# A change to a kernel

A Trainium2 kernel in raw Bass. Each change is traced through the code before it is run; then its result is given, and at the end why.

## The inputs

From the reference program:

~~~python
kernel_name = 'mk_macaron_d1_jaxref_r4_a3cb0b'
~~~

The reference program's inputs, by name, type and shape:

~~~text
L0_attn_x: float32 [2, 2048, 256]
L0_attn_Wq: float32 [256, 256]
L0_attn_bq: float32 [256]
L0_attn_Wk: float32 [256, 1024]
L0_attn_bk: float32 [1024]
L0_attn_Wv: float32 [256, 1024]
L0_attn_bv: float32 [1024]
L0_attn_Wo: float32 [1024, 256]
L0_attn_bo: float32 [256]
L0_attn_Wc: float32 [16, 64]
L0_ffn_W_r: float32 [256, 256]
L0_ffn_W_k: float32 [256, 256]
L0_ffn_W_v: float32 [256, 256]
L0_ffn_mu_r: float32 [256]
L0_ffn_mu_k: float32 [256]
~~~

## The kernel

This version passes the check below. Parts that the changes do not touch are left out, as marked.

~~~python
import concourse.bass as bass
# ... lines 2 to 9 stand in the diff
    BATCH = qk_scratch.shape[0]
    T = x.shape[0] // BATCH
    KT = C // P
    CH = 512
    NCH = T // CH
    BPC = CH // P
    NBLK = T // P
    HEADS, LAT = 16, 64
    HD = C // HEADS
    PAIRS = HEADS // 2
    PRODUCTS = ((0, 0), (0, 1), (0, 2), (1, 0), (1, 1), (2, 0))
    QROWS = len(PRODUCTS) * HD + 1
    SCALE = LAT ** -0.5
# ... lines 23 to 27 left out
    for c in range(NCH):
        UNITS += [(c, j, 0, False) for j in range(BPC * c)]
        UNITS += [(c, BPC * c + i, P * i, True) for i in range(BPC)]
    NU = len(UNITS)
# ... lines 32 to 34 left out
    NDIAG = NCH * BPC
    NP_BUF = 4
    PV_LAG = 3
    GROUPS = NCH // 2
    assert NU % NP_BUF == 0 and NU % 2 == 0
    ctx = ExitStack()
# ... lines 41 to 54 stand in the diff
        ones = sb("ones", [P, 32])
        head_rows = sb("head_rows", [P, KT, HEADS], bf16)
        eps_half = sb("eps_half", [P, BPC])
        tri = sb("tri", [P, P])
        x_sb = sb("x_sb", [P, NBLK, C])
        slots = sb("slots", [P, PAIRS, NBLK * P])
        stats = sb("stats", [P, 2, BPC, 6])
        mv = sb("mv", [P, 2, BPC, 2])
        rstd = sb("rstd", [P, 2, BPC])
        kmax4, kmax, over = sb("kmax4", [HEADS, NCH]), sb("kmax", [HEADS, 1]), sb("over", [HEADS, 1])
# ... lines 65 to 74 stand in the diff
            flat = t[:].rearrange("p a b -> p (a b)")[:, 2 * k:2 * (k + n)].bitcast(fp32)
            return flat.rearrange("p (a b) -> p a b", a=shape[0])
        W = CH * KT
        xn = [view(qs[0], i * W, W, (BPC, C)) for i in range(2)]
        x_r = [view(qs[1], i * W, W, (KT, CH)) for i in range(2)]
        x_k = [view(ks[0], i * W, W, (KT, CH)) for i in range(2)]
        diff = view(ks[1], 0, W, (KT, CH))
# ... lines 82 to 104 stand in the diff
        dve_step, waited = sem("dve_step"), sem("waited")
        stats_ready, rstd_ready, xn_ready = sem("stats_ready"), sem("rstd_ready"), sem("xn_ready")
        pool_step = sem("pool_step")
        xnt_made, xnt_copied = sem("xnt_made"), sem("xnt_copied")
        mixed = sem("mixed")
        gate_made, gate_ready = sem("gate_made"), sem("gate_ready")
        k_made, k_relu, kact_ready = sem("k_made"), sem("k_relu"), sem("kact_ready")
        ffn_made, ffn_read, ffn_added = sem("ffn_made"), sem("ffn_read"), sem("ffn_added")
        q_made, kp_made, v_made = sem("q_made"), sem("kp_made"), sem("v_made")
        q_copied, kp_copied, squares = sem("q_copied"), sem("kp_copied"), sem("squares")
        rounded = sem("rounded")
        v_stored, q_split, k_split = sem("v_stored"), sem("q_split"), sem("k_split")
        q_saved, k_saved = sem("q_saved"), sem("k_saved")
        norms_made, norms_read = sem("norms_made"), sem("norms_read")
        bound_inputs, bound_ready, shift_ready, shift_saved = (
            sem("bound_inputs"), sem("bound_ready"), sem("shift_ready"), sem("shift_saved"))
        over_ready, over_counted, flag_ready = sem("over_ready"), sem("over_counted"), sem("flag_ready")
        pair_loaded = [sem(f"pair_loaded{i}") for i in range(2)]
        ones_rows = sem("ones_rows")
        scored, exped, masked, summed, valued = sem("scored"), sem("exped"), sem("masked"), sem("summed"), sem("valued")
        y_copied, den_made, den_copied = sem("y_copied"), sem("den_made"), sem("den_copied")
        den_sent, den_back, rden_made, rden_sent, rden_back = (
            sem("den_sent"), sem("den_back"), sem("rden_made"), sem("rden_sent"), sem("rden_back"))
        y_scaled, bo_added, o_made, o_added = sem("y_scaled"), sem("bo_added"), sem("o_made"), sem("o_added")
        g_loaded, g_scored, g_read, g_max, g_sent, g_step = (
# ... lines 130 to 135 stand in the diff
            return b * FFN_TURNS + (w * NCH + c)
        def the_pair_before(pp):
            return nc.s_assert_within(pp * 2 - 1, 0, PAIRS - 1,
                                      skip_runtime_bounds_check_because="the first turn is left out")
        def wait_alone(eng, s, count):
            eng.wait_ge(s, count)
            eng.sem_inc(waited, 1)
        G_TURNS, G_STEPS = 2 * NBLK, 4
        g_part = sb("g_part", [P, NCH + 1])
        g_diag = probs[0][:, 0, 0:P]
        g_top = sb("g_top", [P, 1])
        g_shift = sb("g_shift", [P, 2, NBLK], bf16)
        def g_turn(b, p, i):
            return (b * PAIRS + p) * G_TURNS + i
        O_BANKS = 6
# ... lines 151 to 153 left out
        def _(sp):
            for s, n in ((q_saved, 16), (k_saved, 16), (g_sent, 16), (den_sent, 48)):
                sp.sem_inc(s, n)
            def load_x0(c):
                rows = x[c * CH:(c + 1) * CH, :].rearrange("(n p) c -> p n c", p=P)
                sp.dma_start(x_sb[:, c * BPC:(c + 1) * BPC, :], rows).then_inc(x_loaded[c], 16)
            load_x0(0)
            sp.dma_start(wk_raw, wk_t).then_inc(wk_loaded, 16)
            sp.dma_start(b_k_raw[:], bk).then_inc(wk_loaded, 16)
            sp.wait_ge(wc_zeroed, 1)
            for i in range(2):
                sp.dma_start(wc_pair[i * LAT:(i + 1) * LAT, i * HD:(i + 1) * HD], wc_t).then_inc(wc_loaded, 16)
# ... lines 166 to 187 stand in the diff
                for g in range(GROUPS):
                    sp.wait_ge(den_copied, n * GROUPS + (2 + g + 1))
                    sp.dma_start(den_scratch[g], den[0:P:32, g, :]).then_inc(den_sent, 16)
                sp.wait_ge(den_sent, n * (16 * GROUPS) + (16 * GROUPS + 48))
                sp.dma_start(den_c[:], den_scratch.rearrange("g r (a c) -> (g r a) c", c=2 * T // P)).then_inc(den_back, 16)
                sp.wait_ge(rden_made, n + 1)
                sp.dma_start(rden_scratch.rearrange("g r (a c) -> (g r a) c", c=2 * T // P), rden_c[:]).then_inc(rden_sent, 16)
                sp.wait_ge(rden_sent, n * 16 + 16)
                sp.wait_ge(y_scaled, n + 1)
                for h in range(2):
                    src = rden_scratch.rearrange("g (c h) n -> h (g c) n", h=2)[h:h + 1]
                    sp.dma_start(rden[h * LAT:(h + 1) * LAT, :, :],
                                 src.to_broadcast([LAT, NCH, CH])).then_inc(rden_back, 16)
            def load_x(row, c):
                rows = x[bass.ds(row * T + c * CH, CH), :].rearrange("(n p) c -> p n c", p=P)
                sp.dma_start(x_sb[:, c * BPC:(c + 1) * BPC, :], rows).then_inc(x_loaded[c], 16)
            with sp.Fori(0, BATCH) as b:
                for c in range(NCH):
                    for what, parts, split, saved in ((0, q_parts, q_split, q_saved), (1, k_parts, k_split, k_saved)):
                        sp.wait_ge(split, b * NCH + (c + 1))
                        dst = qk_scratch[b, what, :, :, c * CH:(c + 1) * CH].rearrange("s (f p) t -> p (s f) t", p=P)
                        sp.dma_start(dst, parts.rearrange("p s f t -> p (s f) t")).then_inc(saved, 16)
                sp.wait_ge(shift_ready, b + 1)
                sp.dma_start(shift_scratch[b], shift).then_inc(shift_saved, 16)
# ... lines 212 to 216 left out
                general = sp.value_load(flag[0:1, 0:1], min_val=0, max_val=HEADS)
                with sp.If(general > 0):
                    with sp.Fori(0, PAIRS) as p:
                        for s, (qp, kp) in enumerate(PRODUCTS):
# ... lines 221 to 224 left out
                        dst = shift_scratch[b, bass.ds(p * 2, 2), :].rearrange("h (n p) -> p h n", p=P)
                        with nc.allow_non_contiguous_dma(reason="a column of maxima becomes a row"):
                            sp.dma_start(dst, g_shift[:]).then_inc(g_sent, 16)
                        wait_alone(sp, g_sent, (b * PAIRS + p) * 16 + 32)
# ... lines 229 to 238 stand in the diff
                        wait_alone(sp, valued, n * NU + (NU + NP_BUF))
                        with sp.If(pp < PAIRS // 2 - 1):
                            later = nc.s_assert_within(pp * 2 + (par + 2), 0, PAIRS - 1,
# ... lines 242 to 247 stand in the diff
                    sp.dma_start(rows, x_sb[:, c * BPC:(c + 1) * BPC, :]).then_inc(out_stored[c], 16)
                    wait_alone(sp, out_stored[c], b * 16 + 16)
                    with sp.If(b < BATCH - 1):
                        row = nc.s_assert_within(b + 1, 0, BATCH - 1,
# ... lines 252 to 257 stand in the diff
            def transposes(b, st, c):
                pe.wait_ge(xn_ready, ln(b, st, c) + 1)
                pe.wait_ge(xnt_copied, ln(b, st, c) + 1)
                for ft in range(KT):
                    for i in range(BPC):
                        last = nc.tensor.transpose(pa[:, ft, i * P:(i + 1) * P], xn[c % 2][:, i, ft * P:(ft + 1) * P],
                                                   ident[:])
                last.then_inc(xnt_made, 1)
            def ffn(b, w):
                for c in range(NCH):
                    if w == 1 and c == NCH - 1:
                        with pe.If(b < BATCH - 1):
# ... lines 270 to 272 left out
                    if w == 1 and c == 0:
                        pe.wait_ge(o_added, b * NBLK + NBLK)
                    for mt in range(KT):
                        for kt in range(KT):
                            last = mm(pb[:, mt, :], w_k[:, kt, mt * P:(mt + 1) * P], x_k[c % 2][:, kt, :],
                                      start=kt == 0, stop=kt == KT - 1)
                    last.then_inc(k_made, 1)
                    pe.wait_ge(gate_ready, ff(b, w, c) + 1)
                    for i in range(BPC):
                        for kt in range(KT):
                            last = mm(pc[:, i // 2, (i % 2) * C:(i % 2 + 1) * C], x_r[c % 2][:, kt, i * P:(i + 1) * P],
                                      w_r[:, kt, :], start=kt == 0, stop=kt == KT - 1)
                    last.then_inc(gate_made, 1)
# ... lines 286 to 289 left out
                    elif c == NCH - 1:
                        with pe.If(b < BATCH - 1):
# ... lines 292 to 294 left out
                    for i in range(BPC):
                        for kt in range(KT):
                            last = mm(pd[:, i // 2, (i % 2) * C:(i % 2 + 1) * C], kact[c % 2][:, kt, i * P:(i + 1) * P],
# ... lines 298 to 309 stand in the diff
                    turn = b * NCH + c
                    pe.wait_ge(xnt_copied, ln(b, 1, c) + 1 + 1)
                    if c == 0:
                        pe.wait_ge(k_relu, ff(b, 0, NCH - 1) + 1 + 1)
# ... lines 314 to 326 stand in the diff
                        for i in range(2):
                            value_tile(b, 0, c, 2 * what + i)
                    pe.wait_ge(squares, turn * 2 + 2)
                    for what in range(2):
                        for ft in range(KT):
                            last = mm(pb[0:HEADS, what, :], head_rows[:, ft, :], sq[what][:, ft, :],
                                      start=ft == 0, stop=ft == KT - 1)
# ... lines 334 to 340 stand in the diff
                        pe.wait_ge(over_ready, b + 1)
                        wait_alone(pe, norms_read, (b + 1) * NCH)
                        mm(pb[0:1, 0, 0:1], over[:], ones[0:HEADS, 0:1], start=True, stop=True)\
                            .then_inc(over_counted, 1)
            def score(n, par, u):
                c, j, off, _ = UNITS[u]
                pe.wait_ge(exped, n * NU + (u + 1))
                for h in range(2):
                    last = mm(scores[u % 2][:, h, off:], ks[par][0:QROWS, h, j * P:(j + 1) * P],
                              qs[par][0:QROWS, h, c * CH + off:(c + 1) * CH], start=True, stop=True)
                last.then_inc(scored, 1)
            def value(n, par, u):
# ... lines 353 to 359 left out
                for h in range(2):
                    last = mm(pc[h * LAT:(h + 1) * LAT, c % 2, off:], vb[par][:, j, h * LAT:(h + 1) * LAT],
                              probs[u % NP_BUF][:, h, off:], start=u in FIRST, stop=u in LAST)
                last.then_inc(valued, 1)
            def denominators(n, g):
                last_unit = LAST[2 * g + 1]
                pe.wait_ge(summed, n * NU + (last_unit + NP_BUF + 1))
                pe.wait_ge(den_copied, n * GROUPS + (g + 1))
                for r in range(4):
                    last = mm(pd[32 * r:32 * (r + 1), g, :], ones[:], acc[2 * g + r // 2][:, r % 2, :],
                              start=True, stop=True)
                last.then_inc(den_made, 1)
            pe.wait_ge(ident_set, 1)
            pe.sem_inc(valued, NP_BUF)
            pe.sem_inc(den_made, GROUPS)
            pe.wait_ge(wk_loaded, 32)
            pe.wait_ge(wc_loaded, 32)
            for p in range(PAIRS):
                if p == PAIRS // 2:
                    transposes(0, 0, 0)
                for ct in range(KT):
                    mm(pc[:, ct, p * 2 * HD:(p + 1) * 2 * HD], wk_raw[:, p, ct * P:(ct + 1) * P], wc_pair[:],
                       start=True, stop=True)
            per = P // (2 * HD)
            for p in range(PAIRS):
                r = p % per
                last = mm(pb[32 * r:32 * (r + 1), 0, p // per:p // per + 1], wc_pair[:], b_k_raw[:, p:p + 1],
                          start=True, stop=True)
            last.then_inc(kc_done, 1)
# ... lines 389 to 398 stand in the diff
                with pe.If(general > 0):
                    with pe.Fori(0, PAIRS) as p:
                        loads = len(PRODUCTS) * 32
                        wait_alone(pe, g_loaded, (b * PAIRS + p) * loads + loads)
                        for i in range(G_TURNS):
                            h, blk = divmod(i, NBLK)
                            pe.wait_ge(g_read, g_turn(b, p, i) + 1)
                            for k in range(blk // BPC + 1):
                                width = min(CH, (blk + 1) * P - k * CH)
                                last = mm(banks[k][:, 0:width], qs[0][0:QROWS - 1, h, blk * P:(blk + 1) * P],
                                          ks[0][0:QROWS - 1, h, k * CH:k * CH + width], start=True, stop=True)
                            last.then_inc(g_scored, 1)
# ... lines 411 to 414 left out
                def arrived(n_half, par):
                    pe.wait_ge(pair_loaded[par], n_half * LOADS + LOADS)
# ... lines 417 to 419 left out
                with pe.Fori(0, PAIRS // 2) as pp:
                    n0 = b * PAIRS + pp * 2
                    for v in range(2 * NU - PV_LAG):
# ... lines 423 to 427 left out
                        if v == 5:
                            with pe.If(pp > 0):
                                denominators(n0 - 1, GROUPS - 1)
                        if v % NU == LAST[1] + 2:
                            denominators(n0 + v // NU, 0)
                        if v == NU + 5:
                            denominators(n0, GROUPS - 1)
# ... lines 435 to 437 left out
                            value(n0 + 1, 1, NU - PV_LAG + k)
                            score(n0 + 2, 0, k)
                    with pe.Else():
# ... lines 441 to 446 stand in the diff
                for first in range(0, NBLK, O_BANKS):
                    blks = range(first, min(first + O_BANKS, NBLK))
                    for p in range(PAIRS):
                        if first == 0:
                            pe.wait_ge(y_scaled, b * PAIRS + (p + 1) + 1)
                        for blk in blks:
                            if p == 0 and first > 0:
                                pe.wait_ge(o_added, b * NBLK + (blk - O_BANKS + 1))
                            last = mm(banks[2 + blk % O_BANKS][:, 0:C], slots[:, p, blk * P:(blk + 1) * P],
                                      w_o[:, p, :], start=p == 0, stop=p == PAIRS - 1)
                            if p == PAIRS - 1:
                                last.then_inc(o_made, 1)
# ... lines 459 to 461 left out
        @block.scalar
        def _(act):
            A = nc.scalar.activation
# ... lines 465 to 472 stand in the diff
                        with act.If(b < BATCH - 1):
                            copy_xnt(b + 1, 0, 0)
                    act.wait_ge(k_made, ff(b, w, c) + 1)
                    if c >= 2:
                        act.wait_ge(ffn_made, ff(b, w, c - 1))
                    A(kact[c % 2][:], pb[:], ACT.Relu).then_inc(k_relu, 1)
                    act.wait_ge(k_relu, ff(b, w, c) + 1 + 1)
                    A(kact[c % 2][:], kact[c % 2][:], ACT.Square).then_inc(kact_ready, 1)
# ... lines 481 to 483 left out
                    A(gate[c % 2].rearrange("p (a b) c -> p a (b c)", a=2), pc[:], ACT.Sigmoid).then_inc(gate_ready, 1)
# ... lines 485 to 491 left out
            def y_copy(n, p, c):
                act.wait_ge(valued, n * NU + (LAST[c] + NP_BUF + 1))
                dst = slots[:, bass.ds(p, 1), c * CH:(c + 1) * CH].rearrange("p o n -> p (o n)")
                A(dst, pc[:, c % 2, :], ACT.Copy).then_inc(y_copied, 1)
            def den_copy(n, g):
                act.wait_ge(den_made, n * GROUPS + (g + GROUPS + 1))
                act.wait_ge(den_sent, n * (16 * GROUPS) + 48)
                A(den[:, g, :], pd[:, g, :], ACT.Copy).then_inc(den_copied, 1)
            for s in (xnt_copied, gate_ready, k_relu):
# ... lines 501 to 504 left out
            copy_xnt(0, 0, 0)
            act.wait_ge(kc_done, 1)
            A(w_kc[:], pc[:, :, 0:C], ACT.Copy).then_inc(kc_copied, 1)
# ... lines 508 to 516 stand in the diff
                            (pb, qf, b_q, q_made, q_copied, q_parts, q_saved),
                            (pc, kf, b_kc, kp_made, kp_copied, k_parts, k_saved))):
                        act.wait_ge(made, turn + 1)
                        if c > 0:
                            act.wait_ge((q_split, k_split)[what], turn)
                        for mt in range(KT):
                            last = A(dst[:, mt, :], src[:, mt, :], ACT.Identity, bias=bias[:, mt:mt + 1])
                        last.then_inc(copied, 1)
# ... lines 525 to 528 left out
                        A(high[:, 0], dst, ACT.Copy).then_inc(rounded, 1)
# ... lines 530 to 533 left out
                    for what, (src, copied) in enumerate(((qf, q_copied), (kf, kp_copied))):
                        act.wait_ge(copied, turn + 1)
                        A(sq[what], src, ACT.Square).then_inc(squares, 1)
# ... lines 537 to 539 left out
                A(qnorm, qnorm, ACT.Sqrt, scale=kmax[:, 0:1]).then_inc(bound_ready, 1)
                with act.Fori(0, PAIRS // 2) as pp:
                    n0 = b * PAIRS + pp * 2
                    for s in range(2 * NU):
                        par, u = divmod(s, NU)
# ... lines 545 to 571 left out
        def _(pool):
# ... lines 573 to 586 left out
            g.affine_select(out=hr, in_=hr, compare_op=ALU.is_ge, fill=0.0, base=0,
                            pattern=[[P, KT], [-HD, HEADS]], channel_multiplier=1).then_inc(pool_step, 1)
            pool.wait_ge(pool_step, 5)
            g.affine_select(out=hr, in_=hr, compare_op=ALU.is_ge, fill=0.0, base=HD - 1,
                            pattern=[[-P, KT], [HD, HEADS]], channel_multiplier=-1).then_inc(consts_set, 1)
            def ln_power(b, st, c):
                turn = ln(b, st, c)
                wait_alone(pool, stats_ready, turn + 1)
                g.tensor_scalar(rstd[:, c % 2, :], mv[:, c % 2, :, 1], EPS, None, ALU.add).then_inc(pool_step, 1)
                pool.wait_ge(pool_step, turn + 6)
# ... lines 597 to 608 stand in the diff
                wait_alone(pool, q_saved, b * (16 * NCH) + 16 * NCH + 16)
                wait_alone(pool, bo_added, (b + 1) * NBLK)
                for i in range(2):
                    g.memset(ks[i][QROWS - 1:QROWS, :, :], 1.0).then_inc(ones_rows, 1)
                    wait_alone(pool, ones_rows, b * 2 + (i + 1))
                def scale_y(n, p):
                    pool.wait_ge(rden_back, n * 32 + 32)
                    pool.wait_ge(y_copied, n * NCH + (NCH + 2))
                    y = slots[:, bass.ds(p, 1), :].rearrange("p o n -> p (o n)")
                    g.tensor_tensor(y, y, rden[:].rearrange("p a b -> p (a b)"), ALU.mult).then_inc(y_scaled, 1)
                with pool.Fori(0, PAIRS // 2) as pp:
                    n0 = b * PAIRS + pp * 2
                    for par in range(2):
                        for u, (c, j, off, diag) in enumerate(UNITS):
                            if diag:
                                wait_alone(pool, exped, (n0 + par) * NU + (u + 3))
# ... lines 625 to 640 left out
        def _(dve):
            v = nc.vector
            count = [0]
            def link(b, ins, alone=False):
                count[0] += 1
                ins.then_inc(dve_step, 1)
                (wait_alone if alone else type(dve).wait_ge)(dve, dve_step, b * STEPS + count[0])
            def ln_stats(b, st, c, ahead=False):
# ... lines 649 to 652 left out
                else:
                    dve.wait_ge(o_added, b * NBLK + (c + 1) * BPC)
                for i in range(BPC):
                    last = v.bn_stats(stats[:, c % 2, i, :], x_sb[:, c * BPC + i, :])
                link(b - 1 if ahead else b, last, alone=True)
                for i in range(BPC):
                    last = v.bn_aggr(mv[:, c % 2, i, :], stats[:, c % 2, i, :])
                last.then_inc(stats_ready, 1)
            def ln_apply(b, st, c):
# ... lines 662 to 665 left out
                for i in range(BPC):
                    last = v.tensor_scalar(xn[c % 2][:, i, :], x_sb[:, c * BPC + i, :], mv[:, c % 2, i, 0:1],
                                           rstd[:, c % 2, i:i + 1], ALU.subtract, ALU.mult)
                last.then_inc(xn_ready, 1)
            def mix(b, w, c, ahead=False):
                cur, old = xnt[c % 2], xnt[(c + 1) % 2]
                now = b - 1 if ahead else b
                dve.wait_ge(xnt_copied, ln(b, 2 * w, c) + 1 + 1)
# ... lines 674 to 680 left out
                for dst, mu in ((x_r, mur), (x_k, muk)):
                    for kt in range(KT):
                        last = v.scalar_tensor_tensor(dst[c % 2][:, kt, :], diff[:, kt, :], mu[:, kt:kt + 1],
                                                      cur[:, kt, 0:CH], ALU.mult, ALU.add)
                last.then_inc(mixed, 1)
            def add_ffn(b, w, c):
# ... lines 687 to 694 left out
                ins = v.tensor_tensor(xc, xc, prod, ALU.add)
                ins.then_inc(ffn_added, 1)
            def normalise(b, st, c, ahead=False):
                ln_stats(b, st, c, ahead)
                ln_apply(b, st, c)
            def ffn(b, w):
                normalise(b, 2 * w, 2)
                for c in range(NCH):
# ... lines 703 to 707 left out
                        normalise(b, 1, c + 3 - NCH)
                    elif c >= 2:
                        with dve.If(b < BATCH - 1):
# ... lines 711 to 719 stand in the diff
                                b_val[:, half * CH:(half + 1) * CH].rearrange("p (a b) -> p a b", a=per),
                                ALU.add).then_inc(v_stored, 1)
            dve.sem_inc(summed, NP_BUF)
            for s in (ffn_read, mixed, g_read):
                dve.sem_inc(s, 1)
            normalise(0, 0, 0)
            normalise(0, 0, 1)
# ... lines 727 to 736 stand in the diff
                        normalise(b, 1, NCH - 1)
                    for what, (src, parts, split) in enumerate(((qf, q_parts, q_split), (kf, k_parts, k_split))):
                        dve.wait_ge(rounded, turn * 2 + (what + 1))
                        link(b, v.tensor_tensor(rest[what][:], src, parts[:, 0], ALU.subtract))
                        link(b, v.tensor_copy(parts[:, 1], rest[what][:]))
                        v.tensor_tensor(parts[:, 2], rest[what][:], parts[:, 1], ALU.subtract).then_inc(split, 1)
                        if what == 1:
                            dve.wait_ge(norms_made, turn + 1)
                            v.tensor_copy(qnorm[:, c * CH:(c + 1) * CH], pb[0:HEADS, 0, :])
# ... lines 746 to 751 stand in the diff
                    store_v(b, 1, 0, i)
                dve.wait_ge(bound_ready, b + 1)
                v.tensor_scalar(shift, qnorm, -MARGIN, None, ALU.mult).then_inc(shift_ready, 1)
                link(b, v.tensor_reduce(kmax4[:, 0:1], qnorm, AX.X, ALU.max))
                v.tensor_scalar(over[:], kmax4[:, 0:1], SAFE, None, ALU.is_gt).then_inc(over_ready, 1)
                for i in range(2, BPC):
                    store_v(b, 1, 0, i)
# ... lines 759 to 765 stand in the diff
                with dve.If(general > 0):
                    with dve.Fori(0, PAIRS) as p:
                        wait_alone(dve, g_sent, (b * PAIRS + p) * 16 + 16)
                        for i in range(G_TURNS):
                            h, blk = divmod(i, NBLK)
                            k, low = blk // BPC, blk % BPC * P
                            turn = g_turn(b, p, i)
                            def g_link(ins, step):
                                ins.then_inc(g_step, 1)
# ... lines 775 to 784 left out
                            last = v.tensor_scalar(g_shift[:, h, blk:blk + 1], g_top[:], -1.0, None, ALU.mult)
                            last.then_inc(g_read, 1)
# ... lines 787 to 795 left out
                with dve.Fori(0, PAIRS // 2) as pp:
                    n0 = b * PAIRS + pp * 2
                    for par in range(2):
                        n = n0 + par
                        for u, (c, j, off, diag) in enumerate(UNITS):
# ... lines 801 to 804 left out
                            if u in FIRST:
                                dve.wait_ge(den_made, n * GROUPS + (c // 2 + 1))
                                v.tensor_copy(acc[c][:], probs[u % NP_BUF][:]).then_inc(summed, 1)
                            else:
                                dve.wait_ge(summed, n * NU + (u + NP_BUF))
                                a = acc[c][:, :, off:]
                                v.tensor_tensor(a, a, probs[u % NP_BUF][:, :, off:], ALU.add).then_inc(summed, 1)
# ... lines 812 to 818 left out
                dve.wait_ge(bo_added, (b + 1) * NBLK)
                for blk in range(NBLK):
                    dve.wait_ge(o_made, b * NBLK + (blk + 1))
# ... lines 822 to 831 left out
def _layout(inputs):
# ... lines 833 to 838 left out
    return {
# ... lines 840 to 842 left out
        "wq": rows(a["attn_Wq"]), "bq": cols(a["attn_bq"]),
        "wk_t": rows(a["attn_Wk"].T), "bk": cols(a["attn_bk"]), "wc_t": np.ascontiguousarray(a["attn_Wc"].T),
        "wv": rows(a["attn_Wv"]), "bv": a["attn_bv"].reshape(1, -1), "wo": rows(a["attn_Wo"]),
        "bo": a["attn_bo"].reshape(1, -1),
    }
def kernel(**inputs):
# ... lines 849 to 851 left out
    batch, t, c = inputs["L0_attn_x"].shape
    heads = 16
    arrays = {f"in_{k}": v for k, v in _layout(inputs).items()}
    nc = bacc.Bacc("TRN2", target_bir_lowering=False, num_devices=1)
    ins = [nc.dram_tensor(f"in_{k}", arrays[f"in_{k}"].shape, mybir.dt.from_np(arrays[f"in_{k}"].dtype),
# ... lines 857 to 865 stand in the diff
~~~

## The check

Each version is built for the chip and then run in the instruction-level simulator with its race detector on. The run must end, and the outputs must be finite and agree with the reference within bounds. A version can fail by a data race, a semaphore race, a deadlock, NaN or inf, wrong values, a read of memory that it has not written, or a refusal by the build. The simulator fills memory that was never written with NaN and refuses most reads of bytes that still belong to an earlier tile. The race detector takes semaphore waits and drains, with what follows from them, as order. Queue order serves between TensorE's matmuls and transposes, except in the row-tile case below; on another engine it does not order a compute instruction's write after an earlier compute instruction's read, whatever the distance. It also counts as data races, when nothing orders them, two engines on one PSUM bank and 32-partition quadrant, reads included; two matmuls from different row tiles of one tiling mode into one bank and quadrant; and two Pool instructions in which different Q7 cores both read or both write the same 16 partitions, the cores being counted from each operand's start partition. A wait on an engine's compute instruction covers its earlier compute instructions. Most reads of SBUF or PSUM bytes last written under another tensor's name are refused, padding included.

## Change 1, to the kernel above

~~~diff
--- before.py
+++ after.py
@@ -2,8 +2,8 @@
 from concourse import mybir
 from contextlib import ExitStack
 def macaron_block(nc, x, out, ffn_wr, ffn_wk, ffn_wv, mu_r, mu_k, wq, bq, wk_t, bk, wc_t, wv, bv, wo, bo,
-                  qk_scratch, shift_scratch, den_scratch, rden_scratch):
-    fp32, bf16, i32 = mybir.dt.float32, mybir.dt.bfloat16, mybir.dt.int32
+                  qk_scratch, wqk_low_scratch, wval_low_scratch, shift_scratch, den_scratch, rden_scratch):
+    fp32, f32r, bf16, i32 = mybir.dt.float32, mybir.dt.float32r, mybir.dt.bfloat16, mybir.dt.int32
     ALU, ACT, AX = mybir.AluOpType, mybir.ActivationFunctionType, mybir.AxisListType
     P = 128
     C = wq.shape[2]
@@ -41,14 +41,21 @@
     with ctx:
         def sb(name, shape, dt=fp32):
             return ctx.enter_context(nc.sbuf_tensor(name, shape, dt))
+        def region(name, size):
+            sb(name, [P, size // 4])
+            return nc.sbuf_base - size
+        def place(name, shape, dt, at):
+            return nc.alloc_sbuf_tensor_at(name, shape, dt, offset=at)
         def sem(name):
             return ctx.enter_context(nc.semaphore(name))
         w_r, w_k, w_v = sb("w_r", [P, KT, C]), sb("w_k", [P, KT, C]), sb("w_v", [P, KT, C])
         mur, muk = sb("mur", [P, KT]), sb("muk", [P, KT])
-        w_q, b_q = sb("w_q", [P, KT, C]), sb("b_q", [P, KT])
-        w_kc, b_kc = sb("w_kc", [P, KT, C]), sb("b_kc", [P, KT])
-        w_val, b_val = sb("w_val", [P, KT, HEADS * LAT]), sb("b_val", [P, HEADS * LAT])
-        w_o, b_o = sb("w_o", [P, PAIRS, C]), sb("b_o", [P, C])
+        w_q, b_q = sb("w_q", [P, KT, C], f32r), sb("b_q", [P, KT])
+        w_kc, b_kc = sb("w_kc", [P, KT, C], f32r), sb("b_kc", [P, KT])
+        w_val, b_val = sb("w_val", [P, KT, HEADS * LAT], f32r), sb("b_val", [P, HEADS * LAT])
+        wo_bytes = region("wo_bytes", 4 * PAIRS * C)
+        w_o, b_o = place("w_o", [P, PAIRS, C], fp32, wo_bytes), sb("b_o", [P, C])
+        w_val_low = place("w_val_low", [P, KT, HEADS * LAT], f32r, wo_bytes)
         b_k_raw = sb("b_k_raw", [P, PAIRS])
         wc_pair = sb("wc_pair", [P, 2 * HD])
         ident = sb("ident", [P, P])
@@ -65,10 +72,17 @@
         flag = sb("flag", [1, 1], i32)
         qs = [sb(f"qs{i}", [P, 2, T], bf16) for i in range(2)]
         ks = [sb(f"ks{i}", [P, 2, T], bf16) for i in range(2)]
-        vb = [sb(f"vb{i}", [P, NBLK, P]) for i in range(2)]
+        TILE = 4 * KT * CH
+        XNT = -(-4 * KT * (CH + 2) // 32) * 32
+        v_bytes = region("v_bytes", max(4 * 2 * NBLK * P, 2 * (XNT + TILE)))
+        vb = [place(f"vb{i}", [P, NBLK, P], fp32, v_bytes + i * 4 * NBLK * P) for i in range(2)]
         probs = [sb(f"probs{i}", [P, 2, CH]) for i in range(NP_BUF)]
-        acc = [sb(f"acc{i}", [P, 2, CH]) for i in range(NCH)]
-        den = sb("den", [P, GROUPS, CH])
+        acc_bytes = region("acc_bytes", NCH * 4 * 2 * CH)
+        acc = [place(f"acc{i}", [P, 2, CH], fp32, acc_bytes + i * 4 * 2 * CH) for i in range(NCH)]
+        den_bytes = region("den_bytes", 4 * GROUPS * CH)
+        den = place("den", [P, GROUPS, CH], fp32, den_bytes)
+        w_q_low = place("w_q_low", [P, KT, C], f32r, den_bytes)
+        w_kc_low = place("w_kc_low", [P, KT, C], f32r, den_bytes + 4 * KT * C)
         den_c, rden_c = sb("den_c", [P, 2 * T // P]), sb("rden_c", [P, 2 * T // P])
         rden = sb("rden", [P, NCH, CH])
         def view(t, k, n, shape):
@@ -82,23 +96,29 @@
         prod = view(ks[1], W, W, (BPC, C))
         kact = [probs[i] for i in range(2)]
         gate = [probs[2 + i][:].rearrange("p a (b c) -> p (a b) c", b=BPC // KT) for i in range(2)]
-        xnt = [vb[i][:].rearrange("p a b -> p (a b)")[:, 0:KT * (CH + 2)].rearrange("p (a b) -> p a b", a=KT)
-               for i in range(2)]
-        xt = [t[:] for t in acc]
+        xnt_at = [v_bytes + i * (XNT + TILE) for i in range(2)]
+        xnt = [place(f"xnt{i}", [P, KT, CH + 2], fp32, xnt_at[i])[:] for i in range(2)]
+        x_high = [place(f"x_high{i}", [P, KT, CH], f32r, acc_bytes + i * TILE) for i in range(NCH)]
+        x_low = [place(f"x_low{i}", [P, KT, CH], f32r, xnt_at[i % 2] + (XNT if i < 2 else 0)) for i in range(NCH)]
         qf, kf = view(qs[1], 0, W, (KT, CH)), view(qs[1], W, W, (KT, CH))
         q_parts = ks[0][:].rearrange("p a b -> p (a b)")[:, 0:3 * W].rearrange("p (s a b) -> p s a b", s=3, a=KT)
         k_parts = ks[1][:].rearrange("p a b -> p (a b)")[:, 0:3 * W].rearrange("p (s a b) -> p s a b", s=3, a=KT)
         rest = [probs[0], probs[1]]
-        sq = [probs[2 + i][:].rearrange("p a b -> p (a b)")[:, 0:W // 2].bitcast(bf16)
+        sq = [probs[2][:].rearrange("p a b -> p (a b)")[:, i * (W // 2):(i + 1) * (W // 2)].bitcast(bf16)
               .rearrange("p (a b) -> p a b", a=KT) for i in range(2)]
         qnorm = rden[0:HEADS].rearrange("p a b -> p (a b)")
-        shift = den[0:HEADS].rearrange("p a b -> p (a b)").bitcast(bf16)
-        wk_raw = slots[:].rearrange("p a b -> p (a b)")[:, 0:PAIRS * C].rearrange("p (a b) -> p a b", a=PAIRS)
+        shift = probs[3][0:HEADS].rearrange("p a b -> p (a b)").bitcast(bf16)
+        raw = slots[:].rearrange("p a b -> p (a b)")
+        wk_raw = raw[:, 0:PAIRS * C].rearrange("p (a b) -> p a b", a=PAIRS)
+        wv_raw = raw[:, NBLK * P:NBLK * P + KT * HEADS * LAT].rearrange("p (a b) -> p a b", a=KT)
+        wq_raw = raw[:, 2 * NBLK * P:2 * NBLK * P + KT * C].rearrange("p (a b) -> p a b", a=KT)
         pa, pb, pc, pd = (ctx.enter_context(nc.psum_tensor(n, [P, 2, CH], fp32)) for n in ("pa", "pb", "pc", "pd"))
         scores = [pa, pb]
         banks = [t[:, i, :] for t in (pa, pb, pc, pd) for i in range(2)]
         w_loaded, wc_zeroed, wc_loaded, wk_loaded = sem("w_loaded"), sem("wc_zeroed"), sem("wc_loaded"), sem("wk_loaded")
-        attn_w_loaded = sem("attn_w_loaded")
+        raw_w_loaded, bias_loaded, wo_loaded = sem("raw_w_loaded"), sem("bias_loaded"), sem("wo_loaded")
+        w_high, w_low, low_there = sem("w_high"), sem("w_low"), sem("low_there")
+        x_high_made = sem("x_high_made")
         consts_set, ident_set, kc_done, kc_copied = sem("consts_set"), sem("ident_set"), sem("kc_done"), sem("kc_copied")
         x_loaded = [sem(f"x_loaded{c}") for c in range(NCH)]
         out_stored = [sem(f"out_stored{c}") for c in range(NCH)]
@@ -130,6 +150,9 @@
             sem("g_loaded"), sem("g_scored"), sem("g_read"), sem("g_max"), sem("g_sent"), sem("g_step"))
         LN_TURNS, FFN_TURNS = 3 * NCH, 2 * NCH
         V_TILES = NBLK * HEADS * LAT // CH
+        V_ORDER = sorted(range(NCH), key=lambda c: c % 2)
+        def v_tile(half, c, i):
+            return half * NBLK + (V_ORDER.index(c) if half else c) * BPC + i
         def ln(b, st, c):
             return b * LN_TURNS + (st * NCH + c)
         def ff(b, w, c):
@@ -166,22 +189,32 @@
             load_x0(1)
             for dst, src in ((mur, mu_r), (muk, mu_k), (w_k, ffn_wk), (w_r, ffn_wr), (w_v, ffn_wv)):
                 sp.dma_start(dst[:], src).then_inc(w_loaded, 16)
+            for dst, src in ((wq_raw, wq), (wv_raw, wv)):
+                sp.dma_start(dst, src).then_inc(raw_w_loaded, 16)
             for c in range(2, NCH):
                 load_x0(c)
-            for dst, src in ((w_q, wq), (b_q, bq), (w_val, wv), (w_o, wo)):
-                sp.dma_start(dst[:], src).then_inc(attn_w_loaded, 16)
-            sp.dma_start(b_val[:], bv.to_broadcast([P, HEADS * LAT])).then_inc(attn_w_loaded, 16)
-            sp.dma_start(b_o[:], bo.to_broadcast([P, C])).then_inc(attn_w_loaded, 16)
+            sp.dma_start(b_q[:], bq).then_inc(bias_loaded, 16)
+            sp.dma_start(b_val[:], bv.to_broadcast([P, HEADS * LAT])).then_inc(bias_loaded, 16)
+            sp.dma_start(b_o[:], bo.to_broadcast([P, C])).then_inc(bias_loaded, 16)
+            sp.wait_ge(w_low, 2)
+            sp.wait_ge(kc_copied, 3)
+            sp.dma_start(wval_low_scratch, w_val_low[:].bitcast(fp32)).then_inc(low_there, 16)
+            for i, low in enumerate((w_q_low, w_kc_low)):
+                sp.dma_start(wqk_low_scratch[i], low[:].bitcast(fp32)).then_inc(low_there, 16)
             def part_rows(b, p, what, part):
                 src = qk_scratch[b, what, part, bass.ds(p * (2 * HD), 2 * HD), :]
                 return src.rearrange("(h d) t -> d h t", h=2)
             def load_pair(b, p, par):
+                load_qk(b, p, par)
+                load_values(p, par)
+            def load_qk(b, p, par):
                 for s, (qp, kp) in enumerate(PRODUCTS):
                     rows = slice(s * HD, (s + 1) * HD)
                     sp.dma_start(qs[par][rows, :, :], part_rows(b, p, 0, qp)).then_inc(pair_loaded[par], 16)
                     sp.dma_start(ks[par][rows, :, :], part_rows(b, p, 1, kp)).then_inc(pair_loaded[par], 16)
                 src = shift_scratch[b, bass.ds(p * 2, 2), :].rearrange("(o h) t -> o h t", o=1)
                 sp.dma_start(qs[par][QROWS - 1:QROWS, :, :], src).then_inc(pair_loaded[par], 16)
+            def load_values(p, par):
                 sp.dma_start(vb[par][:].rearrange("p a b -> p (a b)"),
                              slots[:, bass.ds(p, 1), :].rearrange("p o n -> p (o n)")).then_inc(pair_loaded[par], 16)
             def reciprocals(n):
@@ -229,10 +262,14 @@
                 with sp.Else():
                     sp.sem_inc(g_loaded, PAIRS * len(PRODUCTS) * 32)
                     sp.sem_inc(g_sent, PAIRS * 16)
-                wait_alone(sp, v_stored, b * V_TILES + V_TILES // 2)
-                for par in range(2):
-                    load_pair(b, par, par)
+                load_qk(b, 0, 0)
+                wait_alone(sp, v_stored, b * V_TILES + (V_TILES // 2 + 2 * BPC))
+                load_values(0, 0)
+                load_qk(b, 1, 1)
                 wait_alone(sp, v_stored, b * V_TILES + V_TILES)
+                load_values(1, 1)
+                wait_alone(sp, low_there, b * 48 + 48)
+                sp.dma_start(w_o[:], wo).then_inc(wo_loaded, 16)
                 with sp.Fori(0, PAIRS // 2) as pp:
                     for par in range(2):
                         n = b * PAIRS + pp * 2 + par
@@ -242,6 +279,10 @@
                                                        skip_runtime_bounds_check_because="the last turn is left out")
                             load_pair(b, later, par)
                         reciprocals(n)
+                for i, low in enumerate((w_q_low, w_kc_low)):
+                    sp.dma_start(low[:].bitcast(fp32), wqk_low_scratch[i]).then_inc(low_there, 16)
+                wait_alone(sp, o_made, b * NBLK + NBLK)
+                sp.dma_start(w_val_low[:].bitcast(fp32), wval_low_scratch).then_inc(low_there, 16)
                 for c in range(NCH):
                     sp.wait_ge(ffn_added, ff(b, 1, c) + 1)
                     rows = out[bass.ds(b * T + c * CH, CH), :].rearrange("(n p) c -> p n c", p=P)
@@ -252,6 +293,7 @@
                                                  skip_runtime_bounds_check_because="the last row is left out")
                         load_x(row, c)
             sp.wait_ge(rden_back, 32 * PAIRS * BATCH)
+            sp.wait_ge(low_there, 48 * (BATCH + 1))
         @block.tensor
         def _(pe):
             mm = nc.tensor.matmul
@@ -298,12 +340,14 @@
                                       w_v[:, kt, :], start=kt == 0, stop=kt == KT - 1)
                     last.then_inc(ffn_made, 1)
             def value_tile(b, half, c, i):
-                tile = half * NBLK + c * BPC + i
+                tile = v_tile(half, c, i)
                 if tile >= 2:
                     pe.wait_ge(v_stored, b * V_TILES + (tile - 1))
-                for kt in range(KT):
-                    last = mm(pd[:, tile % 2, :], xt[c][:, kt, i * P:(i + 1) * P],
-                              w_val[:, kt, half * CH:(half + 1) * CH], start=kt == 0, stop=kt == KT - 1)
+                steps = [(kt, xs, ws) for kt in range(KT)
+                         for xs, ws in ((x_high, w_val), (x_high, w_val_low), (x_low, w_val))]
+                for k, (kt, xs, ws) in enumerate(steps):
+                    last = mm(pd[:, tile % 2, :], xs[c][:, kt, i * P:(i + 1) * P],
+                              ws[:, kt, half * CH:(half + 1) * CH], start=k == 0, stop=k == len(steps) - 1)
                 last.then_inc(v_made, 1)
             def projections(b):
                 for c in range(NCH):
@@ -314,13 +358,16 @@
                         pe.wait_ge(gate_ready, ff(b, 0, NCH - 1) + 1 + 1)
                     else:
                         pe.wait_ge(norms_read, turn)
-                    for what, (dst, wt, made) in enumerate(((pb, w_q, q_made), (pc, w_kc, kp_made))):
+                    for what, (dst, high, low, made) in enumerate(((pb, w_q, w_q_low, q_made),
+                                                                   (pc, w_kc, w_kc_low, kp_made))):
                         if dst is pc and c > 0:
                             pe.wait_ge(kp_copied, turn)
+                        steps = [(kt, ws, xs) for kt in range(KT)
+                                 for ws, xs in ((high, x_high), (high, x_low), (low, x_high))]
                         for mt in range(KT):
-                            for kt in range(KT):
-                                last = mm(dst[:, mt, :], wt[:, kt, mt * P:(mt + 1) * P], xt[c][:, kt, :],
-                                          start=kt == 0, stop=kt == KT - 1)
+                            for k, (kt, ws, xs) in enumerate(steps):
+                                last = mm(dst[:, mt, :], ws[:, kt, mt * P:(mt + 1) * P], xs[c][:, kt, :],
+                                          start=k == 0, stop=k == len(steps) - 1)
                         last.then_inc(made, 1)
                         if c == 0 and what == 0:
                             pe.wait_ge(ffn_read, ff(b, 0, NCH - 1) + 1 + 1)
@@ -334,7 +381,7 @@
                     last.then_inc(norms_made, 1)
                     if c + 2 < NCH:
                         transposes(b, 1, c + 2)
-                for c in range(NCH):
+                for c in V_ORDER:
                     for i in range(BPC):
                         value_tile(b, 1, c, i)
                     if c == 0:
@@ -389,10 +436,10 @@
             pe.wait_ge(w_loaded, 16 * 5)
             pe.wait_ge(consts_set, 3)
             transposes(0, 0, 1)
-            pe.wait_ge(kc_copied, 2)
+            pe.wait_ge(kc_copied, 3)
             with pe.Fori(0, BATCH) as b:
                 ffn(b, 0)
-                pe.wait_ge(attn_w_loaded, 16 * 6)
+                wait_alone(pe, low_there, b * 48 + 48)
                 projections(b)
                 wait_alone(pe, flag_ready, b + 1)
                 general = pe.value_load(flag[0:1, 0:1], min_val=0, max_val=HEADS)
@@ -441,6 +488,7 @@
                         for k in range(PV_LAG):
                             value(n0 + 1, 1, NU - PV_LAG + k)
                 denominators(b * PAIRS + (PAIRS - 1), GROUPS - 1)
+                pe.wait_ge(wo_loaded, b * 16 + 16)
                 wait_alone(pe, exped, (b + 1) * (PAIRS * NU) + 2)
                 wait_alone(pe, y_copied, (b + 1) * (PAIRS * NCH) + 2)
                 wait_alone(pe, den_copied, (b + 1) * (PAIRS * GROUPS) + 2)
@@ -465,8 +513,10 @@
             def copy_xnt(b, st, c):
                 act.wait_ge(xnt_made, ln(b, st, c) + 1)
                 act.wait_ge(mixed, ff(b, st // 2, c) + 1 if st != 1 else ff(b, 1, 0) + 1)
-                dst = xt[c] if st == 1 else xnt[c % 2][:, :, 1:CH + 1]
-                A(dst, pa[:], ACT.Copy).then_inc(xnt_copied, 1)
+                if st == 1:
+                    A(x_high[c][:], pa[:], ACT.Copy).then_inc(x_high_made, 1)
+                else:
+                    A(xnt[c % 2][:, :, 1:CH + 1], pa[:], ACT.Copy).then_inc(xnt_copied, 1)
             def ffn(b, w):
                 for c in range(NCH):
                     if w == 1 and c == NCH - 1:
@@ -508,9 +558,12 @@
             A(b_kc[:], pb[:, 0, 0:KT], ACT.Copy).then_inc(kc_copied, 1)
             act.wait_ge(kc_copied, 2)
             copy_xnt(0, 0, 1)
+            act.wait_ge(raw_w_loaded, 32)
+            A(w_q[:], wq_raw, ACT.Copy).then_inc(w_high, 1)
+            A(w_val[:], wv_raw, ACT.Copy).then_inc(w_high, 1)
             with act.Fori(0, BATCH) as b:
                 ffn(b, 0)
-                act.wait_ge(attn_w_loaded, 16 * 6)
+                act.wait_ge(bias_loaded, 16 * 3)
                 for c in range(NCH):
                     turn = b * NCH + c
                     for what, (src, dst, bias, made, copied, high, saved) in enumerate((
@@ -597,12 +650,15 @@
                 g.tensor_tensor(rstd[:, c % 2, :], rstd[:, c % 2, :], eps_half[:], ALU.pow).then_inc(rstd_ready, 1)
             for c in range(2):
                 ln_power(0, 0, c)
+            pool.wait_ge(w_high, 2)
+            for low, whole, high in ((w_q_low, wq_raw, w_q), (w_val_low, wv_raw, w_val)):
+                g.tensor_tensor(low[:], whole, high[:].bitcast(fp32), ALU.subtract).then_inc(w_low, 1)
             with pool.Fori(0, BATCH) as b:
                 for st in range(2):
                     for c in range(2 if st == 0 else 0, NCH):
                         ln_power(b, st, c)
                 pool.wait_ge(xn_ready, ln(b, 1, NCH - 1) + 1)
-                pool.wait_ge(attn_w_loaded, 16 * 6)
+                pool.wait_ge(bias_loaded, 16 * 3)
                 for i in range(NBLK):
                     g.tensor_tensor(x_sb[:, i, :], x_sb[:, i, :], b_o[:], ALU.add).then_inc(bo_added, 1)
                 wait_alone(pool, k_saved, b * (16 * NCH) + 16 * NCH + 16)
@@ -711,9 +767,14 @@
                             normalise(b + 1, 0, c - 2, ahead=True)
                             if c == NCH - 1:
                                 mix(b + 1, 0, 0, ahead=True)
+                    if w == 0 and c >= 2:
+                        lower(b, c - 2)
                     add_ffn(b, w, c)
+            def lower(b, c):
+                dve.wait_ge(x_high_made, b * NCH + (c + 1))
+                v.tensor_tensor(x_low[c][:], pa[:], x_high[c][:].bitcast(fp32), ALU.subtract).then_inc(xnt_copied, 1)
             def store_v(b, half, c, i):
-                tile, blk, per = half * NBLK + c * BPC + i, c * BPC + i, PAIRS // 2
+                tile, blk, per = v_tile(half, c, i), c * BPC + i, PAIRS // 2
                 dve.wait_ge(v_made, b * V_TILES + (tile + 1))
                 dst = slots[:, half * per:(half + 1) * per, blk * P:(blk + 1) * P]
                 v.tensor_tensor(dst, pd[:, tile % 2, :].rearrange("p (a b) -> p a b", a=per),
@@ -727,10 +788,12 @@
             dve.wait_ge(w_loaded, 16 * 5)
             dve.wait_ge(consts_set, 3)
             mix(0, 0, 0)
+            dve.wait_ge(kc_copied, 2)
+            v.tensor_tensor(w_kc_low[:], pc[:, :, 0:C], w_kc[:].bitcast(fp32), ALU.subtract).then_inc(kc_copied, 1)
             lead = count[0]
             with dve.Fori(0, BATCH) as b:
                 ffn(b, 0)
-                dve.wait_ge(attn_w_loaded, 16 * 6)
+                dve.wait_ge(bias_loaded, 16 * 3)
                 for c in range(NCH):
                     turn = b * NCH + c
                     if c == 0:
@@ -746,6 +809,8 @@
                             v.tensor_reduce(kmax4[:, c:c + 1], pb[0:HEADS, 1, :], AX.X, ALU.max).then_inc(norms_read, 1)
                         for i in range(2):
                             store_v(b, 0, c, 2 * what + i)
+                    if c + 2 < NCH:
+                        lower(b, c + 2)
                 dve.wait_ge(norms_read, (b + 1) * NCH)
                 v.tensor_reduce(kmax[:], kmax4[:], AX.X, ALU.max).then_inc(bound_inputs, 1)
                 for i in range(2):
@@ -759,7 +824,7 @@
                 dve.wait_ge(over_counted, b + 1)
                 v.tensor_copy(flag[:], pb[0:1, 0, 0:1]).then_inc(flag_ready, 1)
                 wait_alone(dve, flag_ready, b + 1)
-                for c in range(1, NCH):
+                for c in V_ORDER[1:]:
                     for i in range(BPC):
                         store_v(b, 1, c, i)
                 general = dve.value_load(flag[0:1, 0:1], min_val=0, max_val=HEADS)
@@ -857,9 +922,11 @@
                           kind="ExternalInput").ap() for k in _IN]
     out = nc.dram_tensor("out", (batch * t, c), mybir.dt.float32, kind="ExternalOutput").ap()
     qk = nc.dram_tensor("qk_scratch", (batch, 2, 3, c, t), mybir.dt.bfloat16, kind="Internal").ap()
+    wqk_low = nc.dram_tensor("wqk_low_scratch", (2, 128, c // 128, c), mybir.dt.float32, kind="Internal").ap()
+    wval_low = nc.dram_tensor("wval_low_scratch", (128, c // 128, heads * 64), mybir.dt.float32, kind="Internal").ap()
     shift = nc.dram_tensor("shift_scratch", (batch, heads, t), mybir.dt.bfloat16, kind="Internal").ap()
     den = nc.dram_tensor("den_scratch", (2, 4, 512), mybir.dt.float32, kind="Internal").ap()
     rden = nc.dram_tensor("rden_scratch", (2, 4, 512), mybir.dt.float32, kind="Internal").ap()
-    macaron_block(nc, ins[0], out, *ins[1:], qk, shift, den, rden)
+    macaron_block(nc, ins[0], out, *ins[1:], qk, wqk_low, wval_low, shift, den, rden)
     r = run_bass_kernel_spmd(nc, [arrays], core_ids=[0])
     return np.asarray(r.results[0]["out"]).reshape(batch, t, c)
~~~

### Trace

1. Hunks in order.
   - Signature: two DRAM scratches and the dtype float32r.
   - Allocation: `region`/`place`. `w_val_low` shares bytes with `w_o`; `w_q_low`/`w_kc_low` with `den`; `x_high` with `acc`; `xnt`/`x_low` with `vb`.
   - Views: both `sq` go into probs[2], `shift` into probs[3], and `wv_raw`/`wq_raw` into `slots`.
   - Semaphores: `raw_w_loaded`, `bias_loaded`, `wo_loaded`, `w_high`, `w_low`, `low_there`, `x_high_made`.
   - `V_ORDER` = [0,2,1,3].
   - SP: raw loads, stores of the low parts, `load_pair` split in two, late `w_o`, reload of the low parts.
   - PE: three matmuls per product.
   - ACT: `x_high`, `w_q`, `w_val`. Pool: two low parts. DVE: `w_kc_low`, `lower`.

2. Sizes. `den_scratch` (2,4,512) gives T=2048, NCH=4, NBLK=16; C=256, KT=2.
   - `w_val_low` is 4·2·1024 = 8192 B and `w_o` is 4·8·256 = 8192 B.
   - `den` is 4096 B; the two low parts are 2048 B each.
   - TILE=4096, XNT=4128, so `v_bytes` is max(16384, 16448) = 16448, a multiple of 32.
   - SBUF growth is about 64 B.
   - `wk_raw`, `wv_raw`, `wq_raw` occupy slots elements 0–2047, 2048–4095 and 4096–4607, which are disjoint.

3. Layout in `v_bytes`: vb0 0–8192, vb1 8192–16384; xnt0 0–4112, x_low2 0–4096, x_low0 4128–8224; xnt1 8224–12336, x_low3 8224–12320, x_low1 12352–16448. x_low0 reaches 32 B into vb1. Can a vb load overwrite x_low too early? `load_values(0, 0)` waits for 16+8 stored tiles. With `V_ORDER`, half-1 tiles 0–7 are chunks 0 and 2, the owners of x_low0 and x_low2. vb1 waits for all 32, which includes x_low0's tail. Pair 0 and pair 1 values lie in half 0, stored by then.

4. Does DVE's tile order match PE's? PE makes chunk 0, then 2, 1, 3. DVE stores chunk 0 in two pieces, then `V_ORDER[1:]`. Both use `v_tile`, so the counts and the pd bank `tile % 2` agree.

5. Startup order. SP issues the raw loads and the x chunks before `sp.wait_ge(w_low, 2)`. ACT reaches `raw_w_loaded` after `copy_xnt(0, 0, 1)`, which needs mixed ≥ 2: one initial plus `mix(0, 0, 0)`. DVE makes that mix before waiting `kc_copied` 2, which ACT gives earlier. Pool waits `w_high` only after `ln_power` 0 and 1. No cycle. `kc_copied` 3 comes only from DVE after 2, so ACT's wait on 2 cannot be met by it. PE's wait on 3 keeps pc from being overwritten before DVE reads it.

6. Are raw weights in `slots` overwritten early? The first `store_v` needs `v_made`; PE enters projections only after `low_there` 48; SP stored the low parts only after `w_low` 2, and Pool's reads follow ACT's through `w_high`. That chain also covers PE's reads of `w_q`, `w_val`, `w_q_low` and `w_val_low`; `kc_copied` 3 covers `w_kc_low`.

7. `low_there`: 48 at the start. Batch 0 adds 32 after the pairs and 16 after `o_made`, giving 96, the value batch 1 awaits. The final wait 48·(BATCH+1) fits. Could a reload meet batch 0's waits on 48? SP issues it after `v_stored` 32, hence after PE has passed.

8. `w_o` is loaded after `v_stored` 32, so `w_val_low` has been read, and after the scratch store. PE waits `wo_loaded` b·16+16. `w_val_low` returns after `o_made` for all blocks. The low q/k parts return after the last `reciprocals`, which waited `den_copied` and `den_sent`. In later batches each low tile was last written through its own name, as a bitcast view. DMA sides are both fp32, so SP makes no cast; the Trainium skill states casts, float32r destinations included, need the GpSimd queue.

9. `xnt_copied` now has two incrementers. In batch 0 it is 1+4=5 after ACT's four st-0 copies; PE needs 5 for `transposes(b,1,0)`, so `lower` 0 follows them. PE needs 6 for the next transpose, hence `lower` 0 done. ACT's st-2 copies follow PE's wait for 9, all four lowers. The increments are ordered. PE's projection c=0 waits for 6, c=1 for 7, c=2 for 8: x_low[c] is present, and `x_high_made` behind it covers x_high.

10. Does `lower` deadlock in the FFN? The transpose placement lines are left out; the printed `elif` arms and the projection loop fit chunks 0 and 1 at c=2 and 3. `lower(b, 0)` stands before `add_ffn(b,0,2)`, needing ACT's copy, which needs mixed for w=0's last chunk. PE's c=3 transpose needs that lower, whose preceding work needs only earlier FFN chunks. `lower(b, 2)` and `lower(b, 3)` stand after store_v of turns 0 and 1, and PE transposes those chunks at the end of the same turns. No cycle appears in printed lines.

11. PSUM. DVE reads pa only after ACT's copy (`x_high_made`), and PE rewrites pa only after `xnt_copied`. PE waits for chunk 3's lower before the last projection, so scores cannot meet a DVE read of pa. Each subtract takes one PSUM and one SBUF input, legal on VectorE; Pool's subtracts are wholly SBUF.

12. Same-engine write after read. x_low2 overwrites xnt0, read by DVE's mix: mix → `mixed` → ACT → `x_high_made` → DVE. `acc` overwrites x_high, which DVE read: `xnt_copied` → PE → scores → ACT exp → DVE. `shift` over gate[1]: `ffn_read` → PE → `kp_made` → ACT → `rounded` → DVE. All have waits.

13. Name rule on xnt. Column 0 must be written per chunk; lines 674–680 are left out. The vb loads already destroyed it before the change, so correct results needed a rewrite per pass. `acc[c]` starts with a full copy at off 0, and `den` is written whole per group.

14. `shift` in probs[3] holds 16×2048 bf16 exactly. ACT's unit 3 overwrites it only after a score, which needs pair 0 loaded from `shift_scratch`; SP's `shift_saved` wait is in left-out lines 212–216. Both sq halves are 512 fp32 of probs[2]; ACT's `made` wait guards the next turn, since PE's projection there comes behind its norm matmuls.

15. Earlier `load_qk(b, 0, 0)`: it overwrites xn and q_parts. The general branch already loaded qs[0]/ks[0] at this point. `flag` comes from a PE matmul behind the last transposes and norms. `load_qk(b, 1, 1)` is later still, after `v_stored` 24.

16. Values: high·high + high·low + low·high drops only low·low, far below fp32-scale bounds. Both matmul operands are float32r in every step. Whether a builder check objects to float32r tiles refilled as fp32 cannot be read here.

17. Weighing: no fault found. The riskiest access is vb over x_low, closed by `V_TILES // 2 + 2 * BPC` and the full wait. Remaining doubt lies in left-out lines and builder checks. The forecast is a pass.

Verdict before the run: it passes the check (chance of passing: 73 in 100).

### Result

The version passed the check.

## Why change 1 passed

A near version failed with a data race:

~~~text
RaceCondition: Single-core race (core 0)
WRITE(vb0_51) without proper synchronization with prior op READ(x_low2_68) which is PE instruction #428, but this WRITE is only synchronized with PE instructions through #401. The current op is SDMA packets on HWDGE queue of SP (qSPDynamicHW) engines 0,1,2,3,4,5,6,7,8,9,10,11,12,13,14,15 (#43 on engine 0).
Prior Instruction I-1282 :  PE Matmult out=[dt.float32@pd_set:[[1024, 128], [1, 512]]] in=[dt.float32r@w_val_set+512:[[2048, 128], [1, 512]], dt.float32r@x_low2_68_set:[[1024, 128], [1, 128]]] start_tensor_calc=False stop_tensor_calc=False tile_size=(128, 128) tile_position=(0, 0) 
[cut]
~~~

From that version to this one:

~~~diff
--- before.py
+++ after.py
@@ -151,4 +151,7 @@
         LN_TURNS, FFN_TURNS = 3 * NCH, 2 * NCH
         V_TILES = NBLK * HEADS * LAT // CH
+        V_ORDER = sorted(range(NCH), key=lambda c: c % 2)
+        def v_tile(half, c, i):
+            return half * NBLK + (V_ORDER.index(c) if half else c) * BPC + i
         def ln(b, st, c):
             return b * LN_TURNS + (st * NCH + c)
@@ -203,4 +206,7 @@
                 return src.rearrange("(h d) t -> d h t", h=2)
             def load_pair(b, p, par):
+                load_qk(b, p, par)
+                load_values(p, par)
+            def load_qk(b, p, par):
                 for s, (qp, kp) in enumerate(PRODUCTS):
                     rows = slice(s * HD, (s + 1) * HD)
@@ -209,4 +215,5 @@
                 src = shift_scratch[b, bass.ds(p * 2, 2), :].rearrange("(o h) t -> o h t", o=1)
                 sp.dma_start(qs[par][QROWS - 1:QROWS, :, :], src).then_inc(pair_loaded[par], 16)
+            def load_values(p, par):
                 sp.dma_start(vb[par][:].rearrange("p a b -> p (a b)"),
                              slots[:, bass.ds(p, 1), :].rearrange("p o n -> p (o n)")).then_inc(pair_loaded[par], 16)
@@ -256,8 +263,10 @@
                     sp.sem_inc(g_loaded, PAIRS * len(PRODUCTS) * 32)
                     sp.sem_inc(g_sent, PAIRS * 16)
-                wait_alone(sp, v_stored, b * V_TILES + V_TILES // 2)
-                for par in range(2):
-                    load_pair(b, par, par)
+                load_qk(b, 0, 0)
+                wait_alone(sp, v_stored, b * V_TILES + (V_TILES // 2 + 2 * BPC))
+                load_values(0, 0)
+                load_qk(b, 1, 1)
                 wait_alone(sp, v_stored, b * V_TILES + V_TILES)
+                load_values(1, 1)
                 wait_alone(sp, low_there, b * 48 + 48)
                 sp.dma_start(w_o[:], wo).then_inc(wo_loaded, 16)
@@ -332,5 +341,5 @@
                     last.then_inc(ffn_made, 1)
             def value_tile(b, half, c, i):
-                tile = half * NBLK + c * BPC + i
+                tile = v_tile(half, c, i)
                 if tile >= 2:
                     pe.wait_ge(v_stored, b * V_TILES + (tile - 1))
@@ -373,5 +382,5 @@
                     if c + 2 < NCH:
                         transposes(b, 1, c + 2)
-                for c in range(NCH):
+                for c in V_ORDER:
                     for i in range(BPC):
                         value_tile(b, 1, c, i)
@@ -766,5 +775,5 @@
                 v.tensor_tensor(x_low[c][:], pa[:], x_high[c][:].bitcast(fp32), ALU.subtract).then_inc(xnt_copied, 1)
             def store_v(b, half, c, i):
-                tile, blk, per = half * NBLK + c * BPC + i, c * BPC + i, PAIRS // 2
+                tile, blk, per = v_tile(half, c, i), c * BPC + i, PAIRS // 2
                 dve.wait_ge(v_made, b * V_TILES + (tile + 1))
                 dst = slots[:, half * per:(half + 1) * per, blk * P:(blk + 1) * P]
@@ -816,5 +825,5 @@
                 v.tensor_copy(flag[:], pb[0:1, 0, 0:1]).then_inc(flag_ready, 1)
                 wait_alone(dve, flag_ready, b + 1)
-                for c in range(1, NCH):
+                for c in V_ORDER[1:]:
                     for i in range(BPC):
                         store_v(b, 1, c, i)
~~~

The weakest place is `vb0` over `x_low2`: both start at `v_bytes`, `x_low2` fills bytes 0–4096 of `vb0`'s 0–8192, and the half-1 value matmuls still read it. The deciding rule is the checker's, and it matches the message: a DMA write needs a wait that covers every earlier read of those bytes by another engine.

In the near version `load_pair` followed a wait for only `V_TILES // 2` = 16 tiles, which is half 0. Chunk 2 came third in half 1, as tiles 24–27. The message names that pair: `WRITE(vb0_51)` against `READ(x_low2_68)` by PE instruction #428. Its operand `w_val_set+512` is the second half's columns, while the write was ordered only through #401.

This version makes chunks 0 and 2 the first eight half-1 tiles through `V_ORDER`, and `v_tile` keeps the numbering equal on PE and DVE. SP waits for 16+8 = 24 before `load_values(0, 0)`. Each `v_stored` follows its `v_made`, so 24 covers every read of `x_low0` and `x_low2`. `load_values(1, 1)` waits for all 32, which covers `x_low1`, `x_low3` and the last 32 bytes of `x_low0` inside `vb1`.

On a chip. No chip run of this version is shown, and a pass in the simulator leaves that open.

The trace in hindsight. Step 3 decided it: its byte map and its count 16+8 name the exact pair of the near version's race and the wait that orders it; step 4 supplies the matching tile numbering. Steps 10, 13 and 14 rested in part on left-out lines (the transpose arms, column 0 of `xnt`, the `shift_saved` wait), as they say; step 12's `ffn_read` increment and step 15's flag wait also stand in left-out lines. The pass settles these for the simulator, and step 16's doubt whether float32r tiles refilled as fp32 are accepted by the build.

To carry over. When new buffers are laid over a DMA's destination, list which chunks share its bytes, find the last matmul that reads them, and check that the DMA's wait count reaches that matmul under the order in which the tiles are really made and stored.
